# Joint K and V projection in one matmul group, with V turned back to token-major by a PE transpose

A Trainium2 kernel in raw Bass, reviewed for correctness before it was run.

## The reference

~~~python
import numpy as np
import jax
import jax.numpy as jnp
def _softmax(x, axis=-1):
    return jax.nn.softmax(x, axis=axis)
def _gelu(x):
    return jax.nn.gelu(x, approximate=True)
def _silu(x):
    return jax.nn.silu(x)
def _sigmoid(x):
    return jax.nn.sigmoid(x)
def _layernorm(x, axis=-1, eps=1e-05):
    m = jnp.mean(x, axis=axis, keepdims=True)
    v = jnp.var(x, axis=axis, keepdims=True)
    return (x - m) / jnp.sqrt(v + eps)
def _scatter_add(tgt, idx, src, axis=0):
    return tgt.at[idx].add(src)
def _segment_sum(src, seg, n):
    return jax.ops.segment_sum(src, seg, n)
kernel_name = 'mk_decoder_postln_d1_seqx_r4_ecc4c3'
def setup_inputs(seed: int=0):
    np.random.seed(seed)
    _w = jnp.asarray
    def _rec_inputs():
        import jax
        import jax.numpy as jnp
        _rk = jax.random.key(seed)
        x = -0.0003929 + 0.9999 * jax.random.normal(jax.random.fold_in(_rk, 1), (32, 256, 256), jnp.float32)
        _lenS = 256 - jax.random.randint(jax.random.fold_in(_rk, 7), (32,), 0, max(1, 256 // 4) + 1, jnp.int32)
        _lenS2 = 120 - jax.random.randint(jax.random.fold_in(_rk, 8), (32,), 0, max(1, 120 // 4) + 1, jnp.int32)
        _ctx_1024P = jax.random.normal(jax.random.fold_in(_rk, 11), (32, 16, 256), jnp.float32)
        _ctx_1024c = jax.random.dirichlet(jax.random.fold_in(_rk, 511), 0.3 * jnp.ones((16,), jnp.float32), (32, 120))
        _ctx_1024t = jnp.einsum('bsk,bkd->bsd', _ctx_1024c, _ctx_1024P)
        _ctx_1024t = _ctx_1024t * jax.lax.rsqrt(jnp.mean(jnp.square(_ctx_1024t)) + 1e-12) * 0.953939
        ctx_1024 = 2.81802e-05 + 1.00001 * (_ctx_1024t + 0.3 * jax.random.normal(jax.random.fold_in(_rk, 611), (32, 120, 256), jnp.float32))
        fside_1xSxS2_0 = 0.000675642 + 1.00031 * jax.random.normal(jax.random.fold_in(_rk, 12), (1, 256, 120), jnp.float32)
        return (x, ctx_1024, fside_1xSxS2_0)
    x, ctx_1024, fside_1xSxS2_0 = _rec_inputs()
    def _L0_attn_setup():
        import jax, jax.numpy as jnp
        import numpy as np
        DIM_IN, DIM_K, DIM_V, NH = (256, 256, 256, 16)
        DK, DV = (DIM_K // NH, DIM_V // NH)
        key = jax.random.key(seed)
        kx, kq, kk, kv = jax.random.split(key, 4)
        x = jax.random.normal(kx, (4, 512, DIM_IN), dtype=jnp.float32)
        Wq = jax.random.normal(kq, (DIM_K, DIM_IN), dtype=jnp.float32) / np.sqrt(DIM_IN)
        Wk = jax.random.normal(kk, (DK, DIM_IN), dtype=jnp.float32) / np.sqrt(DIM_IN)
        Wv = jax.random.normal(kv, (DV, DIM_IN), dtype=jnp.float32) / np.sqrt(DIM_IN)
        return {'x': x, 'Wq': Wq, 'Wk': Wk, 'Wv': Wv}
    _L0_attn_all = _L0_attn_setup()
    _L0_attn_in = {k: v for k, v in _L0_attn_all.items() if k in ('Wq', 'Wk', 'Wv')}
    del _L0_attn_all
    def _L0_xattn_setup():
        import jax, jax.numpy as jnp
        import numpy as np
        import math
        D = 256
        B, S = (8, 512)
        def _proj(x, W1, b1, W2, b2):
            h = jnp.einsum('bsd,od->bso', x, W1) + b1
            return jnp.einsum('bsd,od->bso', h, W2) + b2
        key = jax.random.key(seed)
        ks = jax.random.split(key, 8)
        q = jax.random.normal(ks[0], (B, S, D), dtype=jnp.float32)
        k = jax.random.normal(ks[1], (B, S, D), dtype=jnp.float32)
        v1 = jax.random.normal(ks[2], (B, S, D), dtype=jnp.float32)
        mask = jax.random.normal(ks[3], (1, S, S), dtype=jnp.float32)
        lim = 1.0 / math.sqrt(D)
        W1 = jax.random.uniform(ks[4], (D, D), jnp.float32, -lim, lim)
        b1 = jax.random.uniform(ks[5], (D,), jnp.float32, -lim, lim)
        W2 = jax.random.uniform(ks[6], (D, D), jnp.float32, -lim, lim)
        b2 = jax.random.uniform(ks[7], (D,), jnp.float32, -lim, lim)
        return {'q': q, 'k': k, 'v1': v1, 'mask': mask, 'W1': W1, 'b1': b1, 'W2': W2, 'b2': b2}
    _L0_xattn_all = _L0_xattn_setup()
    _L0_xattn_in = {k: v for k, v in _L0_xattn_all.items() if k in ('W1', 'b1', 'W2', 'b2')}
    del _L0_xattn_all
    def _L0_ffn_setup():
        import jax, jax.numpy as jnp
        import numpy as np
        TOP_K = 2
        EPS = 1e-09
        key = jax.random.key(seed)
        ks = jax.random.split(key, 6)
        B, T, D, H, E = (4, 512, 256, 512, 8)
        x = jax.random.normal(ks[0], (B, T, D), dtype=jnp.float32)
        Wg = jax.random.normal(ks[1], (E, D), dtype=jnp.float32) * 0.02
        W1 = jax.random.normal(ks[2], (E, 2 * H, D), dtype=jnp.float32) * 0.02
        b1 = jax.random.normal(ks[3], (E, 2 * H), dtype=jnp.float32) * 0.02
        Wo = jax.random.normal(ks[4], (D, H), dtype=jnp.float32) * 0.02
        bo = jax.random.normal(ks[5], (D,), dtype=jnp.float32) * 0.02
        return {'x': x, 'Wg': Wg, 'W1': W1, 'b1': b1, 'Wo': Wo, 'bo': bo}
    _L0_ffn_all = _L0_ffn_setup()
    _L0_ffn_in = {k: v for k, v in _L0_ffn_all.items() if k in ('Wg', 'W1', 'b1', 'Wo', 'bo')}
    del _L0_ffn_all
    return {'x': x, 'ctx_1024': ctx_1024, 'fside_1xSxS2_0': fside_1xSxS2_0, 'L0_attn_Wq': _L0_attn_in['Wq'], 'L0_attn_Wk': _L0_attn_in['Wk'], 'L0_attn_Wv': _L0_attn_in['Wv'], 'L0_xattn_W1': _L0_xattn_in['W1'], 'L0_xattn_b1': _L0_xattn_in['b1'], 'L0_xattn_W2': _L0_xattn_in['W2'], 'L0_xattn_b2': _L0_xattn_in['b2'], 'L0_ffn_Wg': _L0_ffn_in['Wg'], 'L0_ffn_W1': _L0_ffn_in['W1'], 'L0_ffn_b1': _L0_ffn_in['b1'], 'L0_ffn_Wo': _L0_ffn_in['Wo'], 'L0_ffn_bo': _L0_ffn_in['bo']}
def reference(x, ctx_1024, fside_1xSxS2_0, L0_attn_Wq, L0_attn_Wk, L0_attn_Wv, L0_xattn_W1, L0_xattn_b1, L0_xattn_W2, L0_xattn_b2, L0_ffn_Wg, L0_ffn_W1, L0_ffn_b1, L0_ffn_Wo, L0_ffn_bo):
    import jax
    import jax.numpy as jnp
    def _L0_attn_ref(x, Wq, Wk, Wv):
        import jax, jax.numpy as jnp
        import numpy as np
        DIM_IN, DIM_K, DIM_V, NH = (256, 256, 256, 16)
        DK, DV = (DIM_K // NH, DIM_V // NH)
        B, S, _ = x.shape
        scale = 1.0 / np.sqrt(DK)
        q = (x @ Wq.T).reshape(B, S, NH, DK).transpose(0, 2, 1, 3)
        k = x @ Wk.T
        v = x @ Wv.T
        dist = jnp.einsum('bhqd,bkd->bhqk', q, k) * scale
        dist = jax.nn.softmax(dist, axis=-1)
        att = jnp.einsum('bhqk,bkd->bhqd', dist, v)
        return att.transpose(0, 2, 1, 3).reshape(B, S, DIM_V)
    def _L0_xattn_ref(q, k, v1, mask, W1, b1, W2, b2):
        import jax, jax.numpy as jnp
        import numpy as np
        import math
        D = 256
        B, S = (8, 512)
        def _proj(x, W1, b1, W2, b2):
            h = jnp.einsum('bsd,od->bso', x, W1) + b1
            return jnp.einsum('bsd,od->bso', h, W2) + b2
        qp = _proj(q, W1, b1, W2, b2)
        kp = _proj(k, W1, b1, W2, b2)
        scale = 1.0 / math.sqrt(qp.shape[-1])
        qk = jnp.einsum('bqd,bkd->bqk', qp, kp) * scale
        qk = qk + mask
        attn = jax.nn.softmax(qk, axis=-1)
        return jnp.einsum('bqk,bkd->bqd', attn, v1)
    def _L0_ffn_ref(x, Wg, W1, b1, Wo, bo):
        import jax, jax.numpy as jnp
        import numpy as np
        TOP_K = 2
        EPS = 1e-09
        E = Wg.shape[0]
        gate_logits = jnp.einsum('btd,ed->bte', x, Wg)
        gate_scores = jax.nn.softmax(gate_logits, axis=-1)
        topk_val, topk_idx = jax.lax.top_k(gate_scores, TOP_K)
        topk_val = topk_val / (topk_val.sum(axis=-1, keepdims=True) + EPS)
        comb = (jax.nn.one_hot(topk_idx, E, dtype=x.dtype) * topk_val[..., None]).sum(axis=-2)
        out = jnp.zeros_like(x)
        for e in range(E):
            h = jnp.einsum('btd,hd->bth', x, W1[e]) + b1[e]
            a, b = jnp.split(h, 2, axis=-1)
            g = a * jax.nn.sigmoid(b)
            eo = jnp.einsum('bth,dh->btd', g, Wo) + bo
            out = out + eo * comb[..., e:e + 1]
        return out
    x = _layernorm(x + _L0_attn_ref(x, L0_attn_Wq, L0_attn_Wk, L0_attn_Wv), axis=-1)
    x = _layernorm(x + _L0_xattn_ref(x, ctx_1024, ctx_1024, fside_1xSxS2_0, L0_xattn_W1, L0_xattn_b1, L0_xattn_W2, L0_xattn_b2), axis=-1)
    x = _layernorm(x + _L0_ffn_ref(x, L0_ffn_Wg, L0_ffn_W1, L0_ffn_b1, L0_ffn_Wo, L0_ffn_bo), axis=-1)
    return x
_drawn_inputs = setup_inputs
def setup_inputs(seed=0):
    import zlib
    import numpy as np
    out = dict(_drawn_inputs(seed))
    spreads = {}
    factors = {'L0_xattn_b1': 28.254, 'L0_xattn_b2': 24.952, 'L0_ffn_b1': 8.0, 'L0_ffn_bo': 2.713}
    for name, (base, spread) in spreads.items():
        noise = np.random.default_rng([zlib.crc32(name.encode()), seed]).standard_normal(out[name].shape)
        drawn = base * np.exp(spread * noise) if base else spread * noise
        out[name] = jnp.asarray(drawn.astype(out[name].dtype))
    for name, factor in factors.items():
        out[name] = (out[name] * factor).astype(out[name].dtype)
    return out
~~~

## The kernel before

This version passed the check below.

Parts that the change does not touch are left out, as marked.

~~~python
from contextlib import ExitStack
import numpy as np
import concourse.bass as bass
from concourse import mybir
F32 = mybir.dt.float32
BF16 = mybir.dt.bfloat16
F32R = mybir.dt.float32r
U32 = mybir.dt.uint32
ALU = mybir.AluOpType
ACT = mybir.ActivationFunctionType
AX = mybir.AxisListType
P = 128
EPS = 1e-5
GATE_EPS = 1e-9
QPART = (0, 1, 0, 1, 0, 2)
KROWS = 96
MROWS = 3
class Step:
    def __init__(self, j, r):
        self.j, self.r = j, r
    def back(self, k):
        return Step(self.j, self.r - k)
    @property
    def fixed(self):
        return isinstance(self.j, int)
    @property
    def n(self):
        return 4 * self.j + self.r
    @property
    def half(self):
# ... lines 31 to 37 left out
def attention(nc, ctx, io, dram):
    B, S, D = io["x"].shape
    SC = io["context"].shape[1]
    NH = 16
    DK = D // NH
    DC = D // P
    QC = S // P
    E = io["wg_t"].shape[1]
    UNITS = 16
    SELF_SCALE = DK ** -0.5
    CROSS_SCALE = D ** -0.5
    GROUP = 4 * SC
    NGROUP = B // 4
    STRIDE = dram["stride"]
    def sb(name, shape, dt=F32):
        return ctx.enter_context(nc.sbuf_tensor(name, shape, dt))
    def ps(name, shape, dt=F32):
        return ctx.enter_context(nc.psum_tensor(name, shape, dt))
    def sem(name):
        return ctx.enter_context(nc.semaphore(name))
    qstack = sb("qstack", [P, 4, NH, S], BF16)
    with (nc.sbuf_tensor("w1", [P, DC, D], F32) as w1, nc.sbuf_tensor("w2t", [P, DC, D], F32) as w2t,
          nc.sbuf_tensor("wc", [P, DC, D], F32) as wc, nc.sbuf_tensor("gram", [P, DC, D], F32) as gram,
          nc.sbuf_tensor("ctx_t", [P, DC, 2, GROUP], F32) as ctx_t):
        pass
    PT = 8
    probs = sb("probs", [P, PT, 2 * S])
    xt = sb("xt", [P, 2, DC, S])
    qpart = sb("qpart", [P, 2, 3, DC, S], BF16)
    qrest = sb("qrest", [P, 2, DC, S])
    krest = sb("krest", [P, 2, S])
    kstack = sb("kstack", [P, 4, S], BF16)
    ident = sb("ident", [P, P])
    ident_b = sb("ident_b", [P, P], BF16)
    neg_half = sb("neg_half", [P, QC])
    neg_one = sb("neg_one", [P, QC])
    eps_c = sb("eps_c", [P, QC])
    one_c = sb("one_c", [P, 1])
    wq = sb("wq", [P, DC, D])
    wk = sb("wk", [P, DC, KROWS])
    wv = sb("wv", [P, DC, DK])
    wg = sb("wg", [P, DC, E])
    mask = sb("mask", [P, QC, SC])
    ones_row = sb("ones_row", [1, P])
    iota_e = sb("iota_e", [P, QC, E])
    b1c = sb("b1c", [P, DC])
    b2c = sb("b2c", [P, DC])
    cvec = sb("cvec", [P, DC])
    uvec = sb("uvec", [P, DC])
    c_dot_c = sb("c_dot_c", [1, 1])
    keymap = sb("keymap", [P, DC, B * SC])
    keybias = sb("keybias", [1, B * SC])
    ksmall = sb("ksmall", [P, 2, S], BF16)
    vaug = sb("vaug", [P, 4, QC, 32])
    negmax = sb("negmax", [P, 2, NH, QC])
    mrest = sb("mrest", [P, 2, NH, QC])
# ... lines 94 to 122 left out
    ROW = D + E + 1
# ... lines 124 to 142 left out
    base = dram["base"]
    psS = ps("psS", [P, 2, 512])
    psT = ps("psT", [P, 2, 512])
    psO = ps("psO", [P, 2, 512])
    psA = ps("psA", [P, 512])
    psB = ps("psB", [P, 512])
    names = [
        "projections_loaded", "setup_loaded", "ctx_group_even", "ctx_group_odd", "consts_made", "wc_product", "c_product", "wc_copied", "gram_product",
        "gram_copied", "keymap_product", "keymap_copied",
        "xt_loaded0", "xt_loaded1", "xres_loaded0", "xres_loaded1", "ctxv_loaded0", "ctxv_loaded1",
        "q_stored", "q_stacked0", "q_stacked1", "m_stacked0", "m_stacked1", "x2_stored0", "x2_stored1",
        "dispatched0", "dispatched1",
        "q_projected", "kv_projected", "max_scored", "m_transposed", "scored", "pv_done", "att_transposed",
        "x1_transposed", "cross_scored", "cprob_transposed", "cross_out", "x2_transposed", "gate_scored", "counted",
        "q1_cast", "kv_cast", "k_mid", "m_copied", "exp_done", "att_copied", "x1t_copied", "cross_exp",
        "cprobt_copied", "x2t_copied", "gate_exp",
        "q_rest", "k_rest", "k_split", "max_reduced", "m_split", "att_normed", "var1_ready", "x1_ready",
        "cross_masked", "y2_ready", "var2_ready", "x2_ready", "gate_max", "hot_ready", "comb_ready", "slots_ready", "slot_link", "stats1_ready",
        "stats2_ready", "den_ready", "m_link", "gate_link", "score_link", "crec_ready",
        "q_split", "y1_ready", "rstd1_ready", "rstd2_ready", "pool_chain",
    ]
    sm = {n: sem(n) for n in names}
    def wait(eng, name, value):
        if isinstance(value, int) and value <= 0:
            return
        eng.wait_ge(sm[name], value)
    def done(b, per=1, k=None):
# ... lines 170 to 182 left out
            step(Step(B // 4, r))
    def load_context_group(eng, g):
        name = "ctx_group_odd" if g % 2 else "ctx_group_even"
        eng.dma_start(ctx_t[:, :, g % 2, :],
                      io["context_t"][:, g * GROUP:(g + 1) * GROUP].rearrange("(c p) k -> p c k", p=P)
                      ).then_inc(sm[name], 16)
    def context_group(t, u):
        places = [(0, UNITS)] * 2 + [(n, k) for n in (1, 2) for k in (3, 8, 13)]
        return [g for g in range(NGROUP) if t.fixed and (t.n, u) == places[g]]
    block = ctx.enter_context(nc.Block())
    @block.sync
    def _(sp):
        for dst, src in ((wq, io["wq_t"].rearrange("(c p) o -> p c o", p=P)),
                         (wv, io["wv_t"].rearrange("(c p) o -> p c o", p=P))):
            sp.dma_start(dst[:, :, :], src).then_inc(sm["projections_loaded"], 16)
        for k in range(KROWS // DK):
            sp.dma_start(wk[:, :, k * DK:(k + 1) * DK],
                         io["wk_t"].rearrange("(c p) o -> p c o", p=P)).then_inc(sm["projections_loaded"], 16)
        def load_setup():
            for dst, src in (
                (w1, io["w1"].rearrange("(c p) o -> p c o", p=P)), (w2t, io["w2_t"].rearrange("(c p) o -> p c o", p=P)),
                (wg, io["wg_t"].rearrange("(c p) o -> p c o", p=P)), (mask, io["mask"].rearrange("(c p) k -> p c k", p=P)),
            ):
                sp.dma_start(dst[:, :, :], src).then_inc(sm["setup_loaded"], 16)
            for dst, src in ((b1c, io["b1"]), (b2c, io["b2"])):
                sp.dma_start(dst[:, :], src).then_inc(sm["setup_loaded"], 16)
            for g in range(2):
                load_context_group(sp, g)
        def load_experts(t):
            H2 = dram["b1"].shape[1] // E
            if t.n == B + 1:
                sp.dma_start(dram["bo"][:, :], io["bo"].unsqueeze(0).to_broadcast([P, D])
                             ).then_inc(dram["biases_loaded"], 16)
                for e in range(E):
                    sp.dma_start(dram["b1"][:, e * H2:(e + 1) * H2], io["f1_b"][e].unsqueeze(0).to_broadcast([P, H2])
                                 ).then_inc(dram["biases_loaded"], 16)
            if t.n == B + 3:
                wait(sp, "pv_done", 4 * B)
                wait(sp, "exp_done", UNITS * B)
                for e in range(E):
                    sp.dma_start(dram["w1_raw"][:, :, e * H2:(e + 1) * H2],
                                 io["f1_t"][e].rearrange("(c p) h -> p c h", p=P)
                                 ).then_inc(dram["w1_loaded"][e], 16)
        def load_xt(b):
            if active(b):
                wait(sp, "kv_projected", done(b.back(2)))
                sp.dma_start(xt[:, b.s2], io["x_t"][bass.ds(b.n, 1)].rearrange("o (c p) s -> p (o c) s", p=P)
                             ).then_inc(sm[f"xt_loaded{b.s2}"], 16)
        def step(t):
# ... lines 232 to 251 left out
            if active(b):
                wait(sp, "m_copied", done(b))
                sp.dma_start(qstack[KROWS:KROWS + MROWS, b.s4], mrows[:, b.s2]).then_inc(sm[f"m_stacked{b.s2}"], 16)
            b = t
            if active(b):
                wait(sp, "q1_cast", done(b))
                wait(sp, "q_split", done(b, 2))
                sp.dma_start(dram["q"][b.s2].rearrange("t (c p) s -> p t c s", p=P), qpart[:, b.s2]
                             ).then_inc(sm["q_stored"], 16)
                wait(sp, "q_stored", done(b, 16))
                wait(sp, "scored", done(b.back(4), UNITS))
                for i, part in enumerate(QPART):
                    sp.dma_start(qstack[i * DK:(i + 1) * DK, b.s4],
# ... lines 265 to 272 left out
    def _(pool):
        pool.memset(ident[:, :], 0.0).then_inc(sm["pool_chain"], 1)
        pool.memset(neg_half[:, :], -0.5)
        pool.memset(neg_one[:, :], -1.0)
# ... lines 277 to 286 left out
        pool.iota(iota_e[:, :, :], pattern=[[0, QC], [1, E]], base=0, channel_multiplier=0,
                  allow_small_or_imprecise_dtypes=True)
        pool.memset(vaug[:, :, :, :], 0.0).then_inc(sm["pool_chain"], 1)
        pool.wait_ge(sm["pool_chain"], 2)
        pool.memset(vaug[:, :, :, DK:DK + 1], 1.0)
# ... lines 292 to 294 left out
        pool.affine_select(out=before[:, :], in_=before[:, :], compare_op=ALU.is_gt, fill=0.0, base=0,
                           pattern=[[1, P]], channel_multiplier=-1)
        pool.tensor_copy(ident_b[:, :], ident[:, :]).then_inc(sm["consts_made"], 1)
        def rstd(b, var, mv, vare, nmean, out, shift, ready):
            wait(pool, var, done(b))
# ... lines 300 to 336 left out
    def _(pe):
        mm = nc.tensor.matmul
        pe.wait_ge(sm["projections_loaded"], 16 * (2 + KROWS // DK))
        pe.wait_ge(sm["consts_made"], 1)
        def fold_projections():
# ... lines 342 to 364 left out
        def map_contexts(g):
# ... lines 366 to 368 left out
            for ic in range(DC):
                for k in range(DC):
                    mm(psO[:, ic, 0:GROUP], gram[:, k, ic * P:(ic + 1) * P], ctx_t[:, k, g % 2, :],
                       start=k == 0, stop=k == DC - 1)
            for k in range(DC):
                last = mm(psT[0:1, 0, 0:GROUP], uvec[:, k:k + 1], ctx_t[:, k, g % 2, :], start=k == 0,
                          stop=k == DC - 1)
            last.then_inc(sm["keymap_product"], 1)
        bank_a = {"x1_transposed": ("x1t_copied", 5, 1, 1), "cross_scored": ("score_link", 5, 1, 1),
                  "m_transposed": ("m_copied", 2, 1, 1), "att_transposed0": ("att_normed", 4, 2, 1),
                  "att_transposed1": ("att_normed", 4, 2, 2), "cross_out": ("y2_ready", 5, 1, 1)}
        bank_b = {"q_projected": ("q_rest", 0, 1, 1), "x2_transposed": ("x2t_copied", 6, 1, 1),
                  "gate_scored": ("gate_link", 6, 7, 1), "cprob_transposed": ("cprobt_copied", 5, 1, 1),
                  "kv_projected": ("k_rest", 0, 1, 1), "counted": ("slot_link", 6, 3, 1)}
        def bank_read(bank, t, use):
            order = list(bank)
            i = order.index(use)
            for k in range(len(order)) if t.fixed else ((i - 1) % len(order),):
                name, lag, per, nth = bank[order[k]]
                b = t.back(lag + (k >= i))
                if b.fixed:
                    b = clamp(b)
                wait(pe, name, per * b.n + nth)
        def att_transpose(t, g):
            b = t.back(4)
            wait(pe, "att_copied", 2 * b.n + g + 1)
            bank_read(bank_a, t, f"att_transposed{g}")
            for c in range(QC):
                for hh in range(2):
                    last = nc.tensor.transpose(psA[:, (c * 2 + hh) * P:(c * 2 + hh + 1) * P],
                                               att_t[:, g, hh * S + c * P:hh * S + (c + 1) * P], ident[:, :])
            last.then_inc(sm["att_transposed"], 1)
        def pv(b, w):
            g, kc = w // 2, w % 2
            wait(pe, "exp_done", UNITS * b.n + 4 * w + 4)
            if kc == 0:
                wait(pe, "att_copied", 2 * b.n + g - 1)
            for i in range(4):
                last = mm(psO[32 * i:32 * i + 32, g, :], vaug[:, b.s4, kc, :], probs[:, (4 * w + i) % PT, :],
                          start=kc == 0, stop=kc == 1)
            last.then_inc(sm["pv_done"], 1)
        def step(t):
            b1, b2, b3, b4, b5, b6 = (t.back(k) for k in range(1, 7))
            for u in range(UNITS):
# ... lines 413 to 424 left out
                if u == 2 and active(t):
                    wait(pe, f"xt_loaded{t.s2}", 16 * t.half + 16)
                    bank_read(bank_b, t, "q_projected")
                    for oc in range(DC):
                        for k in range(DC):
                            last = mm(psB[:, oc * S:(oc + 1) * S], wq[:, k, oc * P:(oc + 1) * P], xt[:, t.s2, k, :],
                                      start=k == 0, stop=k == DC - 1)
                    last.then_inc(sm["q_projected"], 1)
                if u == 4 and active(b5):
                    wait(pe, "x1t_copied", done(b5))
                    bank_read(bank_a, t, "cross_scored")
                    for c in range(QC):
# ... lines 437 to 450 left out
                if u == 6 and active(b2):
                    wait(pe, "m_split", done(b2))
                    bank_read(bank_a, t, "m_transposed")
                    nc.tensor.transpose(psA[0:MROWS * NH * QC, 0:P // 2].bitcast(BF16),
                                        mpart[:, b2.s2].rearrange("p m h c -> p (m h c)"), ident_b[:, :]
                                        ).then_inc(sm["m_transposed"], 1)
                if u == 7 and active(b6):
                    wait(pe, "x2t_copied", done(b6))
                    bank_read(bank_b, t, "gate_scored")
                    for c in range(QC):
                        for k in range(DC):
                            last = mm(psB[:, c * E:(c + 1) * E], x2t[:, b6.s2, k, c * P:(c + 1) * P], wg[:, k, :],
                                      start=k == 0, stop=k == DC - 1)
                    last.then_inc(sm["gate_scored"], 1)
                if u == 8 and active(b4):
                    att_transpose(t, 0)
                if u == 10 and active(b4):
                    att_transpose(t, 1)
                if u == 9 and active(b5):
                    wait(pe, "cross_exp", done(b5))
                    bank_read(bank_b, t, "cprob_transposed")
                    for c in range(QC):
                        last = nc.tensor.transpose(psB[0:SC, c * P:(c + 1) * P], cprob[:, b5.s2, c, :], ident[:, :])
                    last.then_inc(sm["cprob_transposed"], 1)
                if u == 11 and active(t):
                    bank_read(bank_b, t, "kv_projected")
                    for k in range(DC):
                        mm(psB[0:KROWS, 0:S], wk[:, k, :], xt[:, t.s2, k, :], start=k == 0, stop=k == DC - 1)
                    for c in range(QC):
                        for k in range(DC):
                            last = mm(psB[:, S + c * DK:S + (c + 1) * DK], xt[:, t.s2, k, c * P:(c + 1) * P],
                                      wv[:, k, :], start=k == 0, stop=k == DC - 1)
                    last.then_inc(sm["kv_projected"], 1)
                if u == 14 and active(b5):
                    wait(pe, "cprobt_copied", done(b5))
                    wait(pe, f"ctxv_loaded{b5.s2}", 16 * b5.half + 16)
                    bank_read(bank_a, t, "cross_out")
                    for c in range(QC):
                        last = mm(psA[:, c * D:(c + 1) * D], cprob_t[:, b5.s2, c * P:(c + 1) * P], ctxv[:, b5.s2, :],
                                  start=True, stop=True)
                    last.then_inc(sm["cross_out"], 1)
                if u == 15 and active(b6):
                    wait(pe, "hot_ready", done(b6))
                    bank_read(bank_b, t, "counted")
                    h0, h1 = hotsum[:, b6.s2, 0, :], hotsum[:, b6.s2, 1, :]
                    mm(psB[:, 0:E], before[:, :], h0, start=True, stop=True)
                    mm(psB[:, E:2 * E], before[:, :], h1, start=True, stop=False)
                    mm(psB[:, E:2 * E], all_ones[:, :], h0, start=False, stop=True)
                    mm(psB[:, 2 * E:3 * E], all_ones[:, :], h0, start=True, stop=False)
                    mm(psB[:, 2 * E:3 * E], all_ones[:, :], h1, start=False, stop=True
                       ).then_inc(sm["counted"], 1)
                if active(b1):
                    if u == 0:
                        wait(pe, f"q_stacked{b1.s2}", 6 * 16 * (b1.half + 1))
                        wait(pe, "k_split", done(b1))
                    wait(pe, "max_reduced", UNITS * b1.n + u - 1)
                    c, hp = u // 8, u % 8
                    for hh in range(2):
                        last = mm(psS[:, u % 2, hh * S:(hh + 1) * S],
                                  qstack[0:KROWS, b1.s4, 2 * hp + hh, c * P:(c + 1) * P], kstack[0:KROWS, b1.s4, :],
                                  start=True, stop=True)
                    last.then_inc(sm["max_scored"], 1)
                if active(b3):
                    if u == 0:
                        wait(pe, f"m_stacked{b3.s2}", 16 * b3.half + 16)
                    g, kc, i = u // 8, u // 4 % 2, u % 4
                    wait(pe, "exp_done", UNITS * b3.n + u - 1)
                    heads = qstack[0:KROWS + MROWS, b3.s4, 8 * g + i:8 * g + i + 5:4, :]
                    mm(psT[:, u % 2, :], kstack[0:KROWS + MROWS, b3.s4, kc * P:(kc + 1) * P], heads,
                       start=True, stop=True).then_inc(sm["scored"], 1)
                    if u % 4 == 1 and u > 4:
                        pv(b3, u // 4 - 1)
            if t.fixed and t.n == 0:
                fold_projections()
            for g in context_group(t, UNITS):
                map_contexts(g)
            if t.fixed and t.n == 2:
                wait(pe, "keymap_copied", 3 * NGROUP)
        pipeline(pe, step)
    @block.scalar
    def _(act):
        copy = nc.scalar.copy
        act.wait_ge(sm["consts_made"], 1)
        def copy_projections():
            act.wait_ge(sm["wc_product"], 1)
            for oc in range(DC):
                last = copy(wc[:, oc, :], psO[:, oc, 0:D])
            last.then_inc(sm["wc_copied"], 1)
            act.wait_ge(sm["gram_product"], 1)
# ... lines 540 to 556 left out
        def copy_att(b, g):
            wait(act, "pv_done", 4 * b.n + 2 * g + 2)
            wait(act, "att_transposed", 2 * b.n + g - 1)
            copy(att_t[:, g, :], psO[:, g, :]).then_inc(sm["att_copied"], 1)
        def step(t):
            b2, b3, b4, b5, b6 = (t.back(k) for k in range(2, 7))
            for u in range(UNITS):
# ... lines 564 to 571 left out
                if u == 2 and active(b5):
                    wait(act, "x1_transposed", done(b5))
                    wait(act, "cross_scored", done(b5.back(2)))
                    copy(x1t[:, b5.s2].rearrange("p c s -> p (c s)"), psA[:, :]).then_inc(sm["x1t_copied"], 1)
                if u == 3 and active(t):
                    wait(act, "q_projected", done(t))
                    wait(act, "q_stored", done(t.back(2), 16))
                    copy(qpart[:, t.s2, 0].rearrange("p c s -> p (c s)"), psB[:, :]).then_inc(sm["q1_cast"], 1)
                if u == 4 and active(b6):
                    wait(act, f"x2_stored{b6.s2}", 16 * b6.half)
# ... lines 582 to 584 left out
                if u == 6 and active(b6):
                    wait(act, "x2_transposed", done(b6))
                    wait(act, "gate_scored", done(b6.back(2)))
                    copy(x2t[:, b6.s2].rearrange("p c s -> p (c s)"), psB[:, :]).then_inc(sm["x2t_copied"], 1)
                if u == 7 and active(b2):
                    wait(act, "m_transposed", done(b2))
                    wait(act, f"m_stacked{b2.s2}", 16 * b2.half)
                    copy(mrows[:, b2.s2], psA[0:MROWS * NH * QC, 0:P // 2].bitcast(BF16)).then_inc(sm["m_copied"], 1)
                if u == 7 and active(b5):
                    wait(act, "cross_masked", done(b5))
                    wait(act, "cprob_transposed", done(b5.back(2)))
                    wait(act, "y2_ready", done(b5.back(2)))
                    for c in range(QC):
                        last = nc.scalar.activation(cprob[:, b5.s2, c, :], cscore[:, b5.s2, c, :], ACT.Exp,
                                                    bias=cnegmax[:, b5.s2, c:c + 1],
                                                    accum_out=csum[:, b5.s2, c:c + 1])
                    last.then_inc(sm["cross_exp"], 1)
                if u == 10 and active(b5):
                    wait(act, "cprob_transposed", done(b5))
                    wait(act, "cross_out", done(b5.back(2)))
                    copy(cprob_t[:, b5.s2], psB[0:SC, 0:S]).then_inc(sm["cprobt_copied"], 1)
                if u == 11 and active(b6):
                    wait(act, "gate_max", done(b6))
                    wait(act, "comb_ready", done(b6.back(2)))
                    for c in range(QC):
                        nc.scalar.activation(gexp[:, b6.s2, c, :], logits[:, b6.s2, c, :], ACT.Exp,
                                             bias=gneg[:, b6.s2, c:c + 1], accum_out=gsum[:, b6.s2, c:c + 1])
                        last = nc.scalar.activation(gtop[:, b6.s2, c, :], top[:, b6.s2, c, 0:2], ACT.Exp,
                                                    bias=gneg[:, b6.s2, c:c + 1])
                    last.then_inc(sm["gate_exp"], 1)
                if u == 12 and active(t):
                    wait(act, "kv_projected", done(t))
                    wait(act, "pv_done", 4 * (t.n - 3))
                    wait(act, "scored", UNITS * (t.n - 3))
                    copy(vaug[:, t.s4, :, 0:DK], psB[:, S:S + QC * DK].rearrange("p (c d) -> p c d", c=QC))
                    copy(kstack[0:KROWS, t.s4], psB[0:KROWS, 0:S]).then_inc(sm["kv_cast"], 1)
                if u == 13 and active(t):
                    wait(act, "k_rest", done(t))
                    copy(kstack[32:64, t.s4], krest[32:64, t.s2])
                    copy(ksmall[64:80, t.s2], krest[64:80, t.s2]).then_inc(sm["k_mid"], 1)
                if active(b3):
                    wait(act, "scored", UNITS * b3.n + u + 1)
                    if u % 4 == 0:
                        wait(act, "pv_done", 4 * b3.n + u // 4 - 1)
                    nc.scalar.activation(probs[:, u % PT, :], psT[:, u % 2, :], ACT.Exp, scale=SELF_SCALE
                                         ).then_inc(sm["exp_done"], 1)
                    if u == 11:
                        copy_att(b3, 0)
            if t.fixed and t.n == 0:
                copy_projections()
            for g in context_group(t, UNITS):
                copy_keymap(g)
        pipeline(act, step)
    @block.vector
    def _(dve):
# ... lines 640 to 664 left out
        def att_reciprocal(b, g):
            view, rec = att_view(b, g)
            wait(dve, "att_transposed", 2 * b.n + g + 1)
            v.reciprocal(rec, view[:, :, :, DK]).then_inc(sm["den_ready"], 1)
        def att_norm(b, g):
            view, rec = att_view(b, g)
# ... lines 671 to 675 left out
        def split_max(b, k):
            m, r, part = negmax[:, b.s2], mrest[:, b.s2], mpart[:, b.s2]
            if k == 0:
                wait(dve, "max_reduced", UNITS * (b.n + 1))
                wait(dve, "m_transposed", done(b.back(2)))
                v.tensor_copy(part[:, 0], m).then_inc(sm["m_link"], 1)
                return
# ... lines 683 to 689 left out
        def step(t):
            b1, b2, b4, b5, b6, b7 = (t.back(k) for k in (1, 2, 4, 5, 6, 7))
            gate = lambda k: dve.wait_ge(sm["gate_link"], done(b6, 7, k))
            for u in range(UNITS):
# ... lines 694 to 701 left out
                if active(b1):
                    wait(dve, "max_scored", UNITS * b1.n + u + 1)
                    c, hp = u // 8, u % 8
                    v.tensor_reduce(negmax[:, b1.s2, 2 * hp:2 * hp + 2, c],
# ... lines 706 to 710 left out
                if u == 0 and active(b7):
                    wait(dve, "slot_link", 3 * b7.n + 1)
                    v.tensor_tensor(chosen[:, b7.s2], hot[:, b7.s2],
                                    place[:, b7.s2].unsqueeze(2).to_broadcast([P, QC, 2, E]), ALU.mult
                                    ).then_inc(sm["slot_link"], 1)
                if u == 1 and active(b6):
                    moments(stats2, mv2, b6, "var2_ready")
                if u == 1 and active(b7):
                    wait(dve, "slot_link", 3 * b7.n + 2)
                    v.tensor_reduce(slotf[:, b7.s2], chosen[:, b7.s2], AX.X, ALU.add).then_inc(sm["slot_link"], 1)
                if 1 <= u <= 4 and active(b2):
                    split_max(b2, u - 1)
                if u == 2 and active(b7):
                    wait(dve, "slot_link", 3 * b7.n + 3)
                    v.tensor_copy(slots[:, b7.s2], slotf[:, b7.s2].rearrange("p c k -> p (c k)")
                                  ).then_inc(sm["slots_ready"], 1)
                if u == 3 and active(t):
                    wait(dve, "q1_cast", done(t))
                    wait(dve, "q_split", done(t.back(2), 2))
                    v.tensor_tensor(qrest[:, t.s2].rearrange("p c s -> p (c s)"), psB[:, :],
                                    qpart[:, t.s2, 0].rearrange("p c s -> p (c s)"), ALU.subtract
                                    ).then_inc(sm["q_rest"], 1)
                if u == 4 and active(b5):
                    wait(dve, "cross_scored", done(b5))
                    wait(dve, "cross_exp", done(b5.back(2)))
                    v.scalar_tensor_tensor(cscore[:, b5.s2], psA[:, 0:QC * SC].rearrange("p (c k) -> p c k", c=QC),
                                           CROSS_SCALE, mask[:, :, :], ALU.mult, ALU.add).then_inc(sm["score_link"], 1)
# ... lines 738 to 767 left out
                if u == 10 and active(b6):
                    gate(3)
                    v.tensor_tensor(hot[:, b6.s2], iota_e[:, :, :].unsqueeze(2).to_broadcast([P, QC, 2, E]),
                                    topf[:, b6.s2].unsqueeze(3).to_broadcast([P, QC, 2, E]), ALU.is_equal
                                    ).then_inc(sm["gate_link"], 1)
                if u == 11 and active(b6):
                    gate(4)
                    wait(dve, "counted", done(b6.back(2)))
                    v.tensor_tensor(hotsum[:, b6.s2], hot[:, b6.s2, :, 0, :], hot[:, b6.s2, :, 1, :], ALU.add
                                    ).then_inc(sm["hot_ready"], 1)
                if u == 12 and active(t):
                    wait(dve, "kv_cast", done(t))
                    wait(dve, "k_split", done(t.back(2)))
                    v.tensor_tensor(krest[0:KROWS, t.s2], psB[0:KROWS, 0:S], kstack[0:KROWS, t.s4], ALU.subtract
                                    ).then_inc(sm["k_rest"], 1)
                if u == 12 and active(b4):
                    wait(dve, "y1_ready", done(b4))
                    stats(y1, stats1, b4, "stats1_ready")
                if u == 12 and active(b6):
                    wait(dve, "gate_exp", done(b6))
                    v.scalar_tensor_tensor(gden[:, b6.s2], gsum[:, b6.s2], GATE_EPS, gtop[:, b6.s2, :, 0], ALU.mult,
                                           ALU.add).then_inc(sm["gate_link"], 1)
                if u == 13 and active(b4):
                    moments(stats1, mv1, b4, "var1_ready")
                if u == 13 and active(b6):
# ... lines 793 to 795 left out
                if u == 14 and active(t):
                    wait(dve, "k_mid", done(t))
                    v.tensor_tensor(kstack[64:80, t.s4], krest[64:80, t.s2], ksmall[64:80, t.s2], ALU.subtract
                                    ).then_inc(sm["k_split"], 1)
                if u == 13 and active(b5):
                    wait(dve, "cross_exp", done(b5))
                    v.reciprocal(crec[:, b5.s2], csum[:, b5.s2]).then_inc(sm["crec_ready"], 1)
                if u == 14 and active(b6):
# ... lines 804 to 816 left out
            if active(b6):
                gate(7)
                wait(dve, "hot_ready", done(b6))
                for c in range(QC):
                    last = v.scalar_tensor_tensor(x2[:, b6.s2, c, D:D + E], gexp[:, b6.s2, c, :],
                                                  gden[:, b6.s2, c:c + 1], hotsum[:, b6.s2, c, :], ALU.mult, ALU.mult)
                last.then_inc(sm["comb_ready"], 1)
                if not b6.fixed or b6.n >= 2:
                    v.tensor_scalar(x2[:, b6.s2, :, D + E], x2[:, b6.s2, :, D + E], float(2 * S), None, ALU.add)
                wait(dve, "counted", done(b6))
                wait(dve, "slot_link", 3 * b6.n - 2)
                count = psB[:, 0:3 * E].rearrange("p (c e) -> p c e", e=E)
                now, then = base[:, b6.s2, :], base[:, 1 - b6.s2, :]
                v.tensor_tensor(place[:, b6.s2], count[:, 0:QC, :], now.unsqueeze(1).to_broadcast([P, QC, E]), ALU.add)
                v.tensor_tensor(then, count[:, QC, :], now, ALU.add).then_inc(sm["slot_link"], 1)
        pipeline(dve, step)
def experts(nc, ctx, io, dram):
    base = dram["base"]
    T, D = dram["sum"].shape
    T -= P
    E, _, H2 = io["f1_t"].shape
    H = H2 // 2
    DC, HC = D // P, H // P
    ROW = D + E + 1
    STRIDE = dram["stride"]
    TILES = 2 * T // P + E
    def sb(name, shape, dt=F32):
        return ctx.enter_context(nc.sbuf_tensor(name, shape, dt))
    def ps(name, shape, dt=F32):
        return ctx.enter_context(nc.psum_tensor(name, shape, dt))
# ... lines 847 to 869 left out
    with nc.sbuf_tensor("wo_raw", [P, HC, D], F32) as wo_raw:
# ... lines 871 to 894 left out
    sm = {n: ctx.enter_context(nc.semaphore(n)) for n in names}
# ... lines 896 to 911 left out
    POOL_SPLITS = (1, 4, 6)
# ... lines 913 to 919 left out
    def _(sp):
        sp.dma_start(wo_raw[:, :, :], io["wo_t"].rearrange("(c p) d -> p c d", p=P)).then_inc(sm["wo_loaded"], 16)
        sp.wait_ge(sm["wo_split"], 1)
        sp.wait_ge(sm["tables_ready"], 2)
# ... lines 924 to 931 left out
    def _(pool):
# ... lines 933 to 941 left out
        pool.iota(pad[:, ROW - 1:ROW], pattern=[[0, 1]], base=T, channel_multiplier=1,
                  allow_small_or_imprecise_dtypes=True).then_inc(sm["consts_made2"], 1)
        pool.wait_ge(sm["consts_made2"], 2)
        pool.dma_start(dram["lists"][E * STRIDE:E * STRIDE + P, :], pad[:, :]).then_inc(sm["pads_written"], 16)
# ... lines 946 to 1026 left out
    def _(act):
        copy = nc.scalar.copy
        act.wait_ge(sm["wo_loaded"], 16)
        copy(wo_hi[:, :, :], wo_raw[:, :, :]).then_inc(sm["wo_rounded"], 1)
        for e in range(E):
            act.wait_ge(dram["w1_loaded"][e], 16)
            copy(w1_hi[:, :, e * H2:(e + 1) * H2], w1_raw[:, :, e * H2:(e + 1) * H2]).then_inc(sm["w1_rounded"], 1)
        def step(t):
            i = t
            if active(i):
                wait(act, "x_transposed", done(i))
                wait(act, "a_product", done(i.back(2)))
                copy(xet_hi[:, i.s2], psX[:, 0:D]).then_inc(sm["xet_rounded"], 1)
            o = t.back(2)
            if active(o):
                wait(act, "g_transposed", done(o))
                wait(act, "y_product", done(o.back(2)))
                copy(gt_hi[:, o.s2], psG[:, :]).then_inc(sm["gt_rounded"], 1)
            i = t.back(1)
            if active(i):
# ... lines 1047 to 1122 left out
def final_norm(nc, ctx, io, dram):
    T, D = dram["sum"].shape
    T -= P
    QC = 4
    B = T // (P * QC)
    def sb(name, shape, dt=F32):
        return ctx.enter_context(nc.sbuf_tensor(name, shape, dt))
# ... lines 1130 to 1142 left out
    sm = {n: ctx.enter_context(nc.semaphore(n)) for n in names}
# ... lines 1144 to 1221 left out
def decoder_layer(nc, io, out):
    B, S, D = io["x"].shape
    E = io["wg_t"].shape[1]
    H2 = io["f1_b"].shape[1]
    T = B * S
    stride = T + P
    with ExitStack() as ctx:
        dram = {
            "q": nc.dram_tensor("q_parts", (2, 3, D, S), BF16, kind="Internal").ap(),
            "sum": nc.dram_tensor("sums", (T + P, D), F32, kind="Internal").ap(),
            "lists": nc.dram_tensor("lists", (E * stride + P, D + E + 1), F32, kind="Internal").ap(),
            "base": ctx.enter_context(nc.sbuf_tensor("base", [P, 2, E], F32)),
            "b1": ctx.enter_context(nc.sbuf_tensor("f_b1", [P, E * H2], F32)),
            "bo": ctx.enter_context(nc.sbuf_tensor("f_bo", [P, D], F32)),
            "biases_loaded": ctx.enter_context(nc.semaphore("biases_loaded")),
            "w1_loaded": [ctx.enter_context(nc.semaphore(f"w1_loaded{e}")) for e in range(E)],
# ... lines 1238 to 1240 left out
        with nc.sbuf_tensor("w1_raw", [P, D // P, E * H2], F32) as w1_raw:
# ... lines 1242 to 1245 left out
def kernel(**inputs):
# ... lines 1247 to 1249 left out
    D = a["x"].shape[2]
# ... lines 1251 to 1271 left out
    for name, array in laid.items():
        array = np.ascontiguousarray(array)
        arrays[f"in_{name}"] = array
        io[name] = nc.dram_tensor(f"in_{name}", array.shape, mybir.dt.from_np(array.dtype), kind="ExternalInput").ap()
    out = nc.dram_tensor("out", a["x"].shape, F32, kind="ExternalOutput").ap()
# ... lines 1277 to 1280 left out
~~~

## The change

The self-attention stage projected K with `wk` as the stationary operand and V separately with `xt` as the stationary operand. The change puts `wv` beside the six copies of `wk` in one tensor `wkv`, so one accumulation over `xt` gives K in rows 0 to 95 and V transposed in rows 96 to 111. V is copied to `vt`, transposed back on the PE at unit 14 and copied into `vaug` at unit 15. Bank B's use table gains an entry for the new use, and `counted` moves behind it.

~~~diff
--- before.py
+++ after.py
@@ -14,8 +14,9 @@
 GATE_EPS = 1e-9
 QPART = (0, 1, 0, 1, 0, 2)
 KROWS = 96
 MROWS = 3
+VROWS = 16
 class Step:
     def __init__(self, j, r):
         self.j, self.r = j, r
     def back(self, k):
@@ -73,10 +74,10 @@
     neg_one = sb("neg_one", [P, QC])
     eps_c = sb("eps_c", [P, QC])
     one_c = sb("one_c", [P, 1])
     wq = sb("wq", [P, DC, D])
-    wk = sb("wk", [P, DC, KROWS])
-    wv = sb("wv", [P, DC, DK])
+    wkv = sb("wkv", [P, DC, KROWS + VROWS])
+    vt = sb("vt", [KROWS + VROWS, 2, S])
     wg = sb("wg", [P, DC, E])
     mask = sb("mask", [P, QC, SC])
     ones_row = sb("ones_row", [1, P])
     iota_e = sb("iota_e", [P, QC, E])
@@ -151,11 +152,11 @@
         "gram_copied", "keymap_product", "keymap_copied",
         "xt_loaded0", "xt_loaded1", "xres_loaded0", "xres_loaded1", "ctxv_loaded0", "ctxv_loaded1",
         "q_stored", "q_stacked0", "q_stacked1", "m_stacked0", "m_stacked1", "x2_stored0", "x2_stored1",
         "dispatched0", "dispatched1",
-        "q_projected", "kv_projected", "max_scored", "m_transposed", "scored", "pv_done", "att_transposed",
+        "q_projected", "kv_projected", "v_transposed", "max_scored", "m_transposed", "scored", "pv_done", "att_transposed",
         "x1_transposed", "cross_scored", "cprob_transposed", "cross_out", "x2_transposed", "gate_scored", "counted",
-        "q1_cast", "kv_cast", "k_mid", "m_copied", "exp_done", "att_copied", "x1t_copied", "cross_exp",
+        "q1_cast", "kv_cast", "v_copied", "k_mid", "m_copied", "exp_done", "att_copied", "x1t_copied", "cross_exp",
         "cprobt_copied", "x2t_copied", "gate_exp",
         "q_rest", "k_rest", "k_split", "max_reduced", "m_split", "att_normed", "var1_ready", "x1_ready",
         "cross_masked", "y2_ready", "var2_ready", "x2_ready", "gate_max", "hot_ready", "comb_ready", "slots_ready", "slot_link", "stats1_ready",
         "stats2_ready", "den_ready", "m_link", "gate_link", "score_link", "crec_ready",
@@ -191,13 +192,14 @@
         return [g for g in range(NGROUP) if t.fixed and (t.n, u) == places[g]]
     block = ctx.enter_context(nc.Block())
     @block.sync
     def _(sp):
-        for dst, src in ((wq, io["wq_t"].rearrange("(c p) o -> p c o", p=P)),
-                         (wv, io["wv_t"].rearrange("(c p) o -> p c o", p=P))):
-            sp.dma_start(dst[:, :, :], src).then_inc(sm["projections_loaded"], 16)
+        sp.dma_start(wq[:, :, :], io["wq_t"].rearrange("(c p) o -> p c o", p=P)
+                     ).then_inc(sm["projections_loaded"], 16)
+        sp.dma_start(wkv[:, :, KROWS:KROWS + VROWS], io["wv_t"].rearrange("(c p) o -> p c o", p=P)
+                     ).then_inc(sm["projections_loaded"], 16)
         for k in range(KROWS // DK):
-            sp.dma_start(wk[:, :, k * DK:(k + 1) * DK],
+            sp.dma_start(wkv[:, :, k * DK:(k + 1) * DK],
                          io["wk_t"].rearrange("(c p) o -> p c o", p=P)).then_inc(sm["projections_loaded"], 16)
         def load_setup():
             for dst, src in (
                 (w1, io["w1"].rearrange("(c p) o -> p c o", p=P)), (w2t, io["w2_t"].rearrange("(c p) o -> p c o", p=P)),
@@ -378,9 +380,10 @@
                   "m_transposed": ("m_copied", 2, 1, 1), "att_transposed0": ("att_normed", 4, 2, 1),
                   "att_transposed1": ("att_normed", 4, 2, 2), "cross_out": ("y2_ready", 5, 1, 1)}
         bank_b = {"q_projected": ("q_rest", 0, 1, 1), "x2_transposed": ("x2t_copied", 6, 1, 1),
                   "gate_scored": ("gate_link", 6, 7, 1), "cprob_transposed": ("cprobt_copied", 5, 1, 1),
-                  "kv_projected": ("k_rest", 0, 1, 1), "counted": ("slot_link", 6, 3, 1)}
+                  "kv_projected": ("k_rest", 0, 1, 1), "v_transposed": ("v_copied", 0, 2, 2),
+                  "counted": ("slot_link", 6, 3, 1)}
         def bank_read(bank, t, use):
             order = list(bank)
             i = order.index(use)
             for k in range(len(order)) if t.fixed else ((i - 1) % len(order),):
@@ -474,13 +477,10 @@
                     last.then_inc(sm["cprob_transposed"], 1)
                 if u == 11 and active(t):
                     bank_read(bank_b, t, "kv_projected")
                     for k in range(DC):
-                        mm(psB[0:KROWS, 0:S], wk[:, k, :], xt[:, t.s2, k, :], start=k == 0, stop=k == DC - 1)
-                    for c in range(QC):
-                        for k in range(DC):
-                            last = mm(psB[:, S + c * DK:S + (c + 1) * DK], xt[:, t.s2, k, c * P:(c + 1) * P],
-                                      wv[:, k, :], start=k == 0, stop=k == DC - 1)
+                        last = mm(psB[0:KROWS + VROWS, 0:S], wkv[:, k, :], xt[:, t.s2, k, :], start=k == 0,
+                                  stop=k == DC - 1)
                     last.then_inc(sm["kv_projected"], 1)
                 if u == 14 and active(b5):
                     wait(pe, "cprobt_copied", done(b5))
                     wait(pe, f"ctxv_loaded{b5.s2}", 16 * b5.half + 16)
@@ -488,18 +488,11 @@
                     for c in range(QC):
                         last = mm(psA[:, c * D:(c + 1) * D], cprob_t[:, b5.s2, c * P:(c + 1) * P], ctxv[:, b5.s2, :],
                                   start=True, stop=True)
                     last.then_inc(sm["cross_out"], 1)
-                if u == 15 and active(b6):
-                    wait(pe, "hot_ready", done(b6))
-                    bank_read(bank_b, t, "counted")
-                    h0, h1 = hotsum[:, b6.s2, 0, :], hotsum[:, b6.s2, 1, :]
-                    mm(psB[:, 0:E], before[:, :], h0, start=True, stop=True)
-                    mm(psB[:, E:2 * E], before[:, :], h1, start=True, stop=False)
-                    mm(psB[:, E:2 * E], all_ones[:, :], h0, start=False, stop=True)
-                    mm(psB[:, 2 * E:3 * E], all_ones[:, :], h0, start=True, stop=False)
-                    mm(psB[:, 2 * E:3 * E], all_ones[:, :], h1, start=False, stop=True
-                       ).then_inc(sm["counted"], 1)
+                if u == 14 and active(t):
+                    wait(pe, "v_copied", 2 * t.n + 1)
+                    bank_read(bank_b, t, "v_transposed")
                 if active(b1):
                     if u == 0:
                         wait(pe, f"q_stacked{b1.s2}", 6 * 16 * (b1.half + 1))
                         wait(pe, "k_split", done(b1))
@@ -517,10 +510,27 @@
                     wait(pe, "exp_done", UNITS * b3.n + u - 1)
                     heads = qstack[0:KROWS + MROWS, b3.s4, 8 * g + i:8 * g + i + 5:4, :]
                     mm(psT[:, u % 2, :], kstack[0:KROWS + MROWS, b3.s4, kc * P:(kc + 1) * P], heads,
                        start=True, stop=True).then_inc(sm["scored"], 1)
+                if u == 14 and active(t):
+                    for c in range(QC):
+                        last = nc.tensor.transpose(psB[:, S + c * DK:S + (c + 1) * DK],
+                                                   vt[KROWS:KROWS + VROWS, t.s2, c * P:(c + 1) * P],
+                                                   ident[KROWS:KROWS + VROWS, KROWS:KROWS + VROWS])
+                    last.then_inc(sm["v_transposed"], 1)
+                if active(b3):
                     if u % 4 == 1 and u > 4:
                         pv(b3, u // 4 - 1)
+                if u == 15 and active(b6):
+                    wait(pe, "hot_ready", done(b6))
+                    bank_read(bank_b, t, "counted")
+                    h0, h1 = hotsum[:, b6.s2, 0, :], hotsum[:, b6.s2, 1, :]
+                    mm(psB[:, 0:E], before[:, :], h0, start=True, stop=True)
+                    mm(psB[:, E:2 * E], before[:, :], h1, start=True, stop=False)
+                    mm(psB[:, E:2 * E], all_ones[:, :], h0, start=False, stop=True)
+                    mm(psB[:, 2 * E:3 * E], all_ones[:, :], h0, start=True, stop=False)
+                    mm(psB[:, 2 * E:3 * E], all_ones[:, :], h1, start=False, stop=True
+                       ).then_inc(sm["counted"], 1)
             if t.fixed and t.n == 0:
                 fold_projections()
             for g in context_group(t, UNITS):
                 map_contexts(g)
@@ -613,16 +623,21 @@
                                                     bias=gneg[:, b6.s2, c:c + 1])
                     last.then_inc(sm["gate_exp"], 1)
                 if u == 12 and active(t):
                     wait(act, "kv_projected", done(t))
-                    wait(act, "pv_done", 4 * (t.n - 3))
                     wait(act, "scored", UNITS * (t.n - 3))
-                    copy(vaug[:, t.s4, :, 0:DK], psB[:, S:S + QC * DK].rearrange("p (c d) -> p c d", c=QC))
+                    wait(act, "v_transposed", done(t.back(2)))
                     copy(kstack[0:KROWS, t.s4], psB[0:KROWS, 0:S]).then_inc(sm["kv_cast"], 1)
+                    copy(vt[KROWS:KROWS + VROWS, t.s2], psB[KROWS:KROWS + VROWS, 0:S]).then_inc(sm["v_copied"], 1)
                 if u == 13 and active(t):
                     wait(act, "k_rest", done(t))
                     copy(kstack[32:64, t.s4], krest[32:64, t.s2])
                     copy(ksmall[64:80, t.s2], krest[64:80, t.s2]).then_inc(sm["k_mid"], 1)
+                if u == 15 and active(t):
+                    wait(act, "v_transposed", done(t))
+                    wait(act, "pv_done", 4 * (t.n - 3))
+                    copy(vaug[:, t.s4, :, 0:DK], psB[:, S:S + QC * DK].rearrange("p (c d) -> p c d", c=QC)
+                         ).then_inc(sm["v_copied"], 1)
                 if active(b3):
                     wait(act, "scored", UNITS * b3.n + u + 1)
                     if u % 4 == 0:
                         wait(act, "pv_done", 4 * b3.n + u // 4 - 1)
@@ -776,8 +791,9 @@
                     v.tensor_tensor(hotsum[:, b6.s2], hot[:, b6.s2, :, 0, :], hot[:, b6.s2, :, 1, :], ALU.add
                                     ).then_inc(sm["hot_ready"], 1)
                 if u == 12 and active(t):
                     wait(dve, "kv_cast", done(t))
+                    wait(dve, "v_copied", 2 * t.n + 1)
                     wait(dve, "k_split", done(t.back(2)))
                     v.tensor_tensor(krest[0:KROWS, t.s2], psB[0:KROWS, 0:S], kstack[0:KROWS, t.s4], ALU.subtract
                                     ).then_inc(sm["k_rest"], 1)
                 if u == 12 and active(b4):
~~~

## The check

The check is the build for the chip, then a run in the instruction-level simulator with its race detector on. The run must end, and the outputs must be finite and agree with the reference within bounds. The ways it can end:

A. it passes
B. a data race: two accesses to the same memory (SBUF, PSUM or DRAM) that nothing orders, a PSUM bank conflict among them
C. a semaphore race: a wait that different increments can meet, or an increment or clear that is not ordered with a wait and can change what the wait sees
D. deadlock or hang: instructions wait on each other for ever, whether the build finds the cycle, the simulator stops, or the run times out
E. NaN or inf turns up in an output or on the way
F. wrong values: finite, but they differ from the reference by more than the check allows
G. a read of memory that was never written or still holds another tile's data, or an access out of bounds
H. the build refuses the kernel: no space, an operand or instruction that the hardware rules do not allow, or a check of the builder such as low-precision accumulation
I. the chip stops the program with an error

## The review, before the run

**Bank B (`psB`).** This is the riskiest area, because seven uses share one bank.
- The dict order q, x2, gate, cprob, kv, v, counted matches the unit order 2, 5, 7, 9, 11, 14, 15. The looped form of `bank_read`, which waits only on the preceding entry, therefore still chains.
- `v_transposed` waits for `k_rest` ≥ t+1. The explicit `wait(pe, "v_copied", 2 * t.n + 1)` covers ACT's read of rows 96 to 111.
- `counted` uses entry `("v_copied", 0, 2, 2)` with no extra lag, giving 2t+2, which is the `vaug` copy.
- In fixed steps, earlier uses see that entry with lag 1, giving 2t, which step t-1 reached. At t=0 this is 0 and is skipped.
- In the tail, t=32 clamped to 31 gives 64. That equals the total, two increments over 32 batches.
- Between the unit-14 waits and the transposes, PE writes only `psS` and `psT`.

**ACT against DVE on the bank.** Two engines reading one bank and quadrant at once is an error per the Trainium skill's PSUM page. ACT now reads `psB` again after `kv_cast`, but DVE waits for `v_copied` 2t+1 before `krest`. The unit-15 read follows `v_transposed`, which follows `k_rest`. DVE's `count` read follows `counted`, which follows 2t+2.

**`v_copied`.** Both increments come from ACT in program order, so no wait can be met by the wrong one.

**`vt`.** It has two slots. ACT's rewrite waits for `v_transposed` done(t-2). Only rows 96 to 111 are written, and only those are read.

**`vaug`.** It has four slots. The wait `pv_done` ≥ 4(t-3) moved with the copy and covers batch t-4. The readers in `pv` run at least three steps later behind `exp_done`, which ACT raises after the copy. The `kstack` rewrite kept its own `scored` wait.

**Deadlock.**
- PE unit 14 needs ACT unit 12 and DVE unit 12.
- Those need `kv_projected` from unit 11 and `max_scored` from unit 12, both already issued.
- ACT unit 14 needs `scored` 14, which PE issues after waits that ACT unit 12 satisfies.
- ACT unit 15 needs the unit-14 transposes.
- PE's `counted` then needs ACT unit 15 and DVE's `hot_ready` from unit 11. No edge points forward.
- At t=0, `fold_projections` still comes after unit 15 on PE, and `copy_projections` likewise on ACT.

**Loads.** One `wq`, one V and six K transfers make 8×16, equal to `16 * (2 + KROWS // DK)`. `xt` is released by `kv_projected` on the last matmul of the joint group, its final reader.

**Shapes and values.**
- `wkv[:, k, :]` has 112 columns, and N is 256 in one bank.
- The transpose takes [16,128] with a [16,16] identity block and gives [128,16]. The diagonal block of `ident` at 96 is the identity.
- Columns S+16c match the rearranged copy.
- Everything stays fp32, and the arithmetic for V is the same dot product.
- Each accumulation group closes before another starts in the bank.

**Legality.** The transpose operands start at partition 96 with 16 rows. The TensorE page allows row positions 0, 32, 64 and 96, and both operands share the start. `pv` already uses 96 as an output position, but no visible matmul read operands there before. This is the place that deserves the least trust.

**Space.**
- `wkv` takes the 896 bytes of the old pair, and `vt` adds 2 KiB per partition.
- Visible attention buffers with `f_b1` and `bo` come to roughly 158 KB. Allowing 44 to 48 KB for the omitted ones gives about 202 to 206 KB, against about 213 KB usable (208 KiB on the SBUF page).
- The buffers from `qstack` to `krest` add up to exactly the 65,536 bytes of `w1_raw`. `vt` is declared after them, so an overlap there would not touch it.

Chances: A 76, B 6, C 2, D 4, E 1, F 2, G 1, H 7, I 1.

Forecast: A

## The result

The version passed the check. It also gave the right result on a Trainium2 chip.

## Which parts matter

Each of these was run through the same check:

- the change without its part at lines 521 to 621 (from `if u % 4 == 1 and u > 4:`) of the kernel before: deadlocked ("DeadlockException: Deadlock detected! / simulate(): machine quiescent with 16 timeline(s) still parked — deadlock: /   core 0 I-1048: parked on SemWait { wait: SyncWait { sync_type: semaphore, id: 153, ant_name: Some("v_copied"), wait_mode: sem_ge_imm, wait_value: Some(1), wait_reg: None }, receive_overhead_ns: 12 }")

## Why

The rebuilt V path holds because each reuse of `psB`, `vt` and `vaug` is ordered by a wait visible in the change.

**Bank B.** The unit order of its uses is 2, 5, 7, 9, 11, 14, 15 (the 5 rests on omitted lines), which is the order of the `bank_b` entries.
- In looped steps `bank_read` waits only on the preceding entry. For `v_transposed` that is `k_rest` ≥ t+1. For `counted` it is `("v_copied", 0, 2, 2)`, which gives 2t+2, the `vaug` copy.
- The next `q_projected` waits on the `counted` entry. Program order on the PE carries the `v_copied` wait along with it.
- Had `v_transposed` been left out of the table and its `bank_read` call with it, `counted` would in looped steps have had only `k_rest` from the table to wait for. Its matmuls could then write `psB` while ACT was still reading the V columns. This slip was not run.

**The `v_copied` count.** ACT adds one at unit 12 and one at unit 15. Before step t the total is 2t, so 2t+1 means the `vt` copy and 2t+2 means the `vaug` copy. The one left-out run deadlocks with the first increment among the lines removed.
- In code order at step 0, DVE waits for `v_copied` ≥ 1 at unit 12, ahead of the `krest` subtraction. PE waits for it at unit 14, ahead of the transposes.
- By its line numbers the left-out range covers the inserted transposes, the new place of `counted`, and ACT's unit-12 edits, which hold the first increment. The increment that remains is at ACT unit 15.
- ACT cannot reach it. Its unit 13 waits for `k_rest`, which DVE raises only after its own parked wait. Unit 15 also waits for `v_transposed`, whose transposes the left-out range takes away too.
- The message, parked on `v_copied` with value 1, fits this. It does not say whether I-1048 is on DVE or on PE.

**`vt`.** It has two slots, and ACT's rewrite follows `wait(act, "v_transposed", done(t.back(2)))`. Rows 0 to 95 are neither written nor read.

**`vaug`.** It has four slots. `wait(act, "pv_done", 4 * (t.n - 3))` moved together with the copy to unit 15. Left at unit 12 it would still have preceded the copy. Dropped, it would have left the slot of batch t-4 to ACT's other `pv_done` waits earlier in the step (the one at unit 4 is for 4(t-3)) and to PE order behind `v_transposed` (not run). The readers in `pv` come at least three steps later, behind `exp_done`, which ACT raises after the copy.

**Values.** V occupies partitions 96 to 111 in `psB`, in `vt` and in the identity block `ident[KROWS:KROWS + VROWS, KROWS:KROWS + VROWS]`. Keeping the rows but taking columns from 0 would have selected a zero block and zeroed V (not run). Output columns `S + c * DK` match the rearranged copy.

**Loads.** One, one and six transfers give the 8×16 that PE waits for.

**Not settled.** The single left-out run removes the transposes, the new place of `counted` and ACT's unit-12 edits together, so it does not isolate the first increment. It does not test the table entry, the slot guards or the DVE wait one by one. Space and the helpers `done` and `clamp` rest on omitted lines, and the pass covers them only as a whole.

## On a chip

A simulator pass leaves open the timing of PSUM accesses: the PSUM page the review cites says colliding reads on one bank and quadrant can return wrong data, near the edge of the overlap even without an error. Here the version also gave the right result on a Trainium2 chip, which answers this for that result and not for every timing.

## The review in hindsight

The forecast was right. Two steps decided it. One was working the bank table through with numbers ("`counted` uses entry `("v_copied", 0, 2, 2)` with no extra lag, giving 2t+2"). The other was placing PE, ACT and DVE units in order until "No edge points forward". The left-out run agrees: with ACT's unit-12 increment among the lines removed, the wait for value 1 parks.

One argument is sound but stricter than the rule it cites. The review cites the rule for "one bank and quadrant" and then credits DVE's `v_copied` wait with keeping the `krest` read apart from ACT's copy. That read takes `psB[0:KROWS, 0:S]`, quadrants 0 to 2, while the `vt` copy takes rows 96 to 111, quadrant 3. By the cited rule these two reads may overlap. The wait is the stricter, whole-bank ordering. It also means `k_rest` implies that the `vt` copy is done. Whether the check would have failed without it was not run.

The place it trusted least, operands starting at partition 96, turned out to be accepted.

## What to carry to other kernels

When a new use is put into a shared PSUM bank, add it to the reuse chain in issue order and work out the wait value of its successor as well as its own. When a semaphore gets two increments per trip, write down which access each odd and even value stands for, and check that the first increment comes before every wait that guards the way to the second. In the left-out run, which removed the early increment along with other lines, a wait for its first value stayed parked and the run deadlocked. Check PSUM reads by two engines per bank and 32-partition quadrant, using the actual row ranges.
